# A change to a kernel

A Trainium2 kernel in raw Bass. Each change is traced through the code before it is run; then its result is given, and at the end why.

## The inputs

From the reference program:

~~~python
kernel_name = 'mk_xattn_ffn_d4_seqx_r4_09db22'
~~~

The reference program's inputs, by name, type and shape:

~~~text
x: float32 [4, 512, 256]
ctx_1024: float32 [4, 64, 256]
L0_xattn_Wq: float32 [256, 256]
L0_xattn_bq: float32 [256]
L0_xattn_Wkv: float32 [256, 512]
L0_xattn_bkv: float32 [512]
L0_xattn_Wo: float32 [256, 256]
L0_xattn_bo: float32 [256]
L0_ffn_router_w: float32 [256, 8]
L0_ffn_gate_proj: float32 [8, 256, 704]
L0_ffn_up_proj: float32 [8, 256, 704]
L0_ffn_down_proj: float32 [8, 704, 256]
L1_xattn_fm_w: float32 [16, 16]
L1_xattn_fm_b: float32 [16]
L1_xattn_fc_w: float32 [256, 512]
L1_xattn_fc_b: float32 [256]
L1_ffn_w_ln1: float32 [256]
L1_ffn_w_ln2: float32 [256]
L1_ffn_W_kvd: float32 [256, 64]
L1_ffn_W_qd: float32 [256, 64]
L1_ffn_W_ku: float32 [64, 128]
L1_ffn_W_qu: float32 [64, 128]
L1_ffn_W_vu: float32 [64, 256]
L1_ffn_W_ropeq: float32 [64, 128]
L1_ffn_W_ropek: float32 [256, 128]
L1_ffn_W_o: float32 [256, 256]
L1_ffn_Wg_s: float32 [256, 256]
L1_ffn_Wu_s: float32 [256, 256]
L1_ffn_Wd_s: float32 [256, 256]
L1_ffn_Wg_r: float32 [7, 256, 256]
L1_ffn_Wu_r: float32 [7, 256, 256]
L1_ffn_Wd_r: float32 [7, 256, 256]
L1_ffn_W_router: float32 [256, 7]
L1_ffn_routing_bias: float32 [7]
L2_ffn_w_gate: float32 [704, 256]
L2_ffn_w_up: float32 [704, 256]
L2_ffn_w_down: float32 [256, 704]
L3_xattn_w_q: float32 [256, 256]
L3_xattn_b_q: float32 [256]
L3_xattn_w_k: float32 [256, 256]
L3_xattn_b_k: float32 [256]
L3_xattn_w_v: float32 [256, 256]
L3_xattn_b_v: float32 [256]
L3_xattn_w_o: float32 [256, 256]
L3_xattn_b_o: float32 [256]
L3_ffn_Wg: float32 [256, 8]
L3_ffn_W1: float32 [8, 256, 512]
L3_ffn_W2: float32 [8, 256, 512]
L3_ffn_W3: float32 [8, 512, 256]
~~~

## The kernel

This version passes the check below. Parts that the changes do not touch are left out, as marked.

~~~python
import itertools
from contextlib import ExitStack
import numpy as np
import concourse.bass as bass
from concourse import mybir
ALU = mybir.AluOpType
ACT = mybir.ActivationFunctionType
F32 = mybir.dt.float32
BF16 = mybir.dt.bfloat16
I32 = mybir.dt.int32
U32 = mybir.dt.uint32
AX_X = mybir.AxisListType.X
P = 128
B, S, D = 4, 512, 256
T = B * S // P
TB = S // P
KC = D // P
L = 64
H, HD = 16, 16
# ... lines 20 to 23 left out
NE = 8
TOP = 2
LN_EPS, RMS_EPS, L2_EPS = 1e-5, 1e-5, 1e-12
NEG = -1.0e30
FP4_BLOCK = 16
class Layout:
# ... lines 30 to 44 left out
    def order(self, centred=False):
# ... lines 46 to 50 left out
HALVES = Layout(NE, P // 2)
QUARTERS = Layout(NE - 1, P // 4)
ROUTED = HALVES.blocks
# ... lines 54 to 56 left out
def _constants():
    p = np.arange(P)
    parts = {
# ... lines 60 to 68 left out
        "spread": ((p[:, None, None] % 32) == 2 * np.arange(4)[None, :, None] + np.arange(2 * HD)[None, None, :] // HD).reshape(P, -1),
        "iota8": np.tile(np.arange(NE), (P, 1)),
        "full": np.tile(np.arange(T) * P, (P, 1)),
        "iotab": np.tile(np.arange(ROUTED), (P, 1)),
        "tri9": np.tile((np.arange(NE)[None, :] < np.arange(NE + 1)[:, None]).ravel(), (P, 1)),
# ... lines 74 to 81 stand in the diff
        "quarters": np.tile(QUARTERS.units(), (P, 1)),
        "iota64": np.tile(np.arange(L), (P, 1)),
    }
    r = p // H
    inv = np.float32(1.0) / np.float32(10000.0) ** (np.arange(0, HH, 2, dtype=np.float32) / np.float32(HH))
# ... lines 87 to 89 left out
    at = 0
# ... lines 91 to 93 left out
    return np.concatenate([np.asarray(v, np.float32) for v in parts.values()], axis=1)
def positive(n):
    return not isinstance(n, int) or n > 0
def within(n, count):
    return n if isinstance(n, int) else n.with_bounds(min_val=0, max_val=count - 1)
class Semaphores:
# ... lines 100 to 106 left out
    def __call__(self, name):
        self.made.append(self.nc.alloc_semaphore(f"{self.tag}_{name}"))
        return self.made[-1]
def bcast(ap, axis, n):
    ap = ap.unsqueeze(axis)
    shape = list(ap.shape)
    shape[axis] = n
    return ap.broadcast_to(shape)
# ... lines 115 to 118 left out
def build(nc, ctx, ins, out):
    def sb(name, shape, dt=F32):
        return ctx.enter_context(nc.sbuf_tensor(name, shape, dt))
    consts = sb("consts", [P, ins["consts"].shape[1]])
    def const(k):
        return consts[:, CONST[k][0]:CONST[k][1]]
# ... lines 125 to 127 left out
    xn = sb("xn", [P, T, D])
# ... lines 129 to 135 left out
    causal_h = sb("causal_h", [P, P], BF16)
    before_h, ones_h = sb("before_h", [P, P], BF16), sb("ones_h", [P, P], BF16)
# ... lines 138 to 154 stand in the diff
    loads = []
    def matrix(name, n_in, n_out):
        t = sb(f"w_{name}", [P, n_in // P, n_out])
        loads.append((t[:], ins[name].rearrange("(k p) n -> p k n", p=P)))
        return t
    def rows(name, n_in, n_out):
        t = sb(f"w_{name}", [n_in, n_out])
        loads.append((t[:], ins[name]))
        return t
# ... lines 164 to 186 left out
    w.q3, w.k3, w.v3, w.o3 = (matrix(f"L3_xattn_w_{k}T", D, D) for k in "qkvo")
# ... lines 188 to 209 left out
        at = h % 4 * 2 * HD + h // 4 * HD
# ... lines 211 to 223 left out
        sem = Semaphores(nc, st, "p")
# ... lines 225 to 262 left out
                nc.vector.tensor_copy(before_h[:], const("before")).then_inc(prep, 1)
# ... lines 264 to 286 left out
    def stay_busy(to, count):
        columns = to.shape[-1] // P
        for _ in range(count):
            nc.tensor.matmul(to.rearrange("p (a c) -> p a c", c=P), ident_h[:], bcast(ones_h[:], 1, columns), start=True, stop=True)
    def normalise(tag, x, xn, rms_weight=None, router=None, stats=None, stats_of_xn=None, arriving=None, early=(), rows=None):
# ... lines 292 to 509 left out
            banks = {n: [ps(f"{n}{j}", [P, S]) for j in range(2)] for n in ("sc", "pt", "ob")}
# ... lines 511 to 810 left out
    def cross_attention_turned(tag, wq, wk, wv, wo, bq, bk, bv, bo, loads=(), arriving=None, counted_already=False):
        ROWS = 4
        R = P // ROWS
        UT = 2
        U = UT * P
# ... lines 816 to 1128 left out
    def latent_attention(tag, x):
        PARTS = 3
        Q_PARTS, K_PARTS = (0, 1, 0, 1, 1, 2, 0, 2), (0, 1, 1, 2, 0, 1, 2, 0)
        RUNS = ((0, 2), (2, 4), (4, 6), (6, 7), (7, 8))
        SIDE = 4
# ... lines 1134 to 1137 left out
        with ExitStack() as st:
# ... lines 1139 to 1142 left out
            parts = nc.dram_tensor(f"{tag}_parts", [2, B, PARTS * HD, H, S], BF16, kind="Internal").ap()
# ... lines 1144 to 1153 left out
            with ExitStack() as s2:
# ... lines 1155 to 1160 left out
                split = [s2.enter_context(nc.sbuf_tensor(f"{tag}p_split{n}", [P, 2, PARTS, S], BF16)) for n in range(2)]
# ... lines 1162 to 1302 left out
            with ExitStack() as s2:
                sem2 = Semaphores(nc, s2, f"{tag}a")
                ps2 = lambda n, s: s2.enter_context(nc.psum_tensor(f"{tag}a_{n}", s, F32))
                tmp2 = lambda n, s: s2.enter_context(nc.sbuf_tensor(f"{tag}a_{n}", s, F32))
                half = lambda n, s: s2.enter_context(nc.sbuf_tensor(f"{tag}a_{n}", s, BF16))
                ORDER = (3, 1, 2, 0)
                FLAT = 2 * SIDE * S // P
# ... lines 1310 to 1328 left out
                sums_rows, rc_rows = (nc.dram_tensor(f"{tag}_{n}", [2, SIDE, S], F32, kind="Internal").ap() for n in ("sums", "rc"))
# ... lines 1330 to 1563 left out
    def experts(tag, layer, x, wr, w_gate, w_up, w_down, F, rms_weight=None, shared=None, bias=None, outer=None,
# ... lines 1565 to 1567 left out
        NB = lay.blocks
        into = x if outer is None else outer
        with ExitStack() as st:
# ... lines 1571 to 1574 left out
            token = tmp("token", [P, ROUTED], U32)
# ... lines 1576 to 1603 left out
    class SummedBlocks:
        def __init__(self, st, tag, x, w_gate, w_up, w_down, F, E):
            self.w_gate, self.w_up, self.F, self.E = w_gate, w_up, F, E
            self.xb = [st.enter_context(nc.sbuf_tensor(f"{tag}k_xb{j}", [P, D], F32)) for j in range(2)]
            self.wgu = [st.enter_context(nc.sbuf_tensor(f"{tag}k_wgu0", [P, KC, 2 * F], F32))]
# ... lines 1609 to 1616 stand in the diff
            homes = [inner, xn, xnT] if self.FC > 4 else [inner, xnT]
# ... lines 1618 to 1636 left out
    class SharedExpert:
        def __init__(self, st, tag, w_gate, w_up, w_down, F, into, fills, kept):
            self.FC, self.into, self.fills, self.kept, self.tag = F // P, into, fills, kept, tag
            FC = self.FC
# ... lines 1641 to 1686 left out
        def hidden(self, dve, b):
            dve.wait_ge(self.sg_done, b + 1)
            dve.wait_ge(self.up_made, b + 1)
            if b >= 2:
                dve.wait_ge(self.y_made, b * 2 - 2)
            for f in range(self.FC):
                last = nc.vector.tensor_tensor(self.hT[b % 2][:, f, :], self.up[:, f, :], self.sg[:, f, :], ALU.mult)
            last.then_inc(self.h_done, 1)
        def add(self, dve, b):
            for g in range(2):
                dve.wait_ge(self.y_made, b * 2 + g + 1)
                tiles = slice(b * TB + g * 2, b * TB + g * 2 + 2)
                nc.vector.tensor_tensor(self.into[:, tiles, :], self.yp[g][:], self.into[:, tiles, :], ALU.add).then_inc(self.added, 1)
    def route(tag, lp, E, wt, slot, owner, token, bias, x, outer, beside=None, plan=None, lay=None, first_rows=None):
        NB = lay.blocks
        with ExitStack() as st:
            sem = Semaphores(nc, st, f"{tag}r")
            tmp = lambda n, s, dt=F32: st.enter_context(nc.sbuf_tensor(f"{tag}r_{n}", s, dt))
            ps = lambda n, s: st.enter_context(nc.psum_tensor(f"{tag}r_{n}", s, F32))
# ... lines 1706 to 1708 left out
            both, base, pick = tmp("both", [P, T, NE], BF16), tmp("base", [P, T, NE]), [tmp(f"pick{k}", [P, T, NE]) for k in range(TOP)]
# ... lines 1710 to 1716 left out
            diff, tot = tmp("diff", [P, T]), tmp("tot", [P, T])
            small = ps("small", [P, S])
            rank = small[:, 0:T * NE].rearrange("p (t e) -> p t e", e=NE)
            count = small[:, T * NE:(T + 1) * NE]
            found = small[:, (T + 1) * NE:(T + 1) * NE + 2 * NB].rearrange("p (n b) -> p n b", n=2)
            place_i, place, at_i, at = ([tmp(f"{n}{k}", [P, T], dt) for k in range(TOP)] for n, dt in (
                ("place_i", U32), ("place", F32), ("at_i", U32), ("at", F32)))
            place_hot = [tmp(f"place_hot{k}", [P, T, P], BF16) for k in range(TOP)]
            at_hot = [tmp(f"at_hot{k}", [P, T, NB]) for k in range(TOP)]
# ... lines 1726 to 1735 stand in the diff
                beside.banks(st)
                summed = sem("summed")
            routed = sem("routed")
            sent, hot, token_made = sem("sent"), sem("hot"), sem("token")
            lg_done, prob_done, max_done, idx_done, step, ranked, counted, weighed = (sem(n) for n in (
                "lgd", "prob", "max", "idx", "step", "rank", "count", "wt"))
            with nc.Block() as block:
                @block.tensor
                def _(pe):
# ... lines 1745 to 1765 left out
                    if beside is None:
                        stay_busy(idle[:], 44)
                    pe.wait_ge(hot, 3 * TOP)
                    for t in range(T):
                        for k in range(TOP):
                            last = nc.tensor.matmul(found, place_hot[k][:, t, :], numbers[k][:, t, :, :],
# ... lines 1772 to 1778 stand in the diff
                            beside.down(pe, b)
                @block.sync
                def _(sp):
                    sp.dma_start(x_rows[0:T * P, :].rearrange("(t p) d -> p t d", p=P), xn[:]).then_inc(sent, 16)
                    if plan is not None:
                        if plan.LEFT:
                            sp.dma_start(x_rows[T * P:, :].rearrange("(t p) d -> p t d", p=P), xn[:, 0:2, :]).then_inc(sent, 16)
                            sp.wait_ge(left_cleared, 1)
# ... lines 1787 to 1790 left out
                        if plan.LEFT:
# ... lines 1792 to 1801 stand in the diff
                        sp.wait_ge(summed, 1)
# ... lines 1803 to 1806 left out
                def _(pool):
                    if plan is not None and plan.LEFT:
                        plan.clear_left(left_cleared)
                        pool.wait_ge(left_cleared, 1)
                    if outer is not None:
# ... lines 1812 to 1821 stand in the diff
                        for n in range(2):
# ... lines 1823 to 1829 stand in the diff
                                .then_inc(rows_in[n], 16)
                @block.scalar
                def _(act):
                    if bias is not None:
                        act.wait_ge(lg_done, 2)
                        nc.scalar.activation(lg[:, :, 0:E], lb[:, :, 0:E], ACT.Sigmoid).then_inc(prob_done, 1)
# ... lines 1836 to 1839 left out
                                beside.silu(act, b)
# ... lines 1841 to 1852 stand in the diff
                        nc.vector.tensor_tensor(lb[:, :, 0:E], lp[:, :, 0:E], bcast(bias[:], 1, T), ALU.add).then_inc(lg_done, 1)
                        dve.wait_ge(prob_done, 1)
                    else:
                        nc.vector.tensor_copy(lg[:], lp[:, :, 0:NE]).then_inc(lg_done, 1)
# ... lines 1857 to 1870 left out
                    if bias is None:
                        nc.vector.tensor_tensor(diff[:], m8[:, :, 0], m8[:, :, 1], ALU.subtract).then_inc(weighed, 1)
# ... lines 1873 to 1950 left out
                    if beside is not None:
                        dve.wait_ge(summed, 1)
# ... lines 1953 to 1957 left out
                    for k in range(TOP):
                        nc.vector.tensor_scalar(numbers[k][:, :, 1, :], at_hot[k][:], const("place"), None, ALU.mult)\
                            .then_inc(hot, 1)
# ... lines 1961 to 1966 stand in the diff
                        dve.wait_ge(step, 31)
                        nc.vector.scalar_tensor_tensor(token_f[:], found[:, 0, :], float(P), token_p[:], ALU.mult, ALU.add)\
                            .then_inc(step, 1)
# ... lines 1970 to 2000 stand in the diff
                        for b in (2, 3):
                            beside.add(dve, b)
    def blocks(tag, F, lay, owner, token, plan, rounds=None, result=None):
        assert F % P in (0, P // 2)
        FC, FULL, LEFT = plan.FC, plan.FULL, plan.LEFT
        NB, HALF = lay.blocks, lay.unit
        PIECES = [(slice(0, P), slice(0, FULL))] + ([(slice(0, LEFT), slice(FULL, FC))] if LEFT else [])
        BANK = 2 * D
        order = lay.order(centred=True)
# ... lines 2010 to 2016 left out
        with ExitStack() as st:
            sem = Semaphores(nc, st, f"{tag}b")
            tmp = lambda n, s: st.enter_context(nc.sbuf_tensor(f"{tag}b_{n}", s, F32))
            ps = lambda n, s: st.enter_context(nc.psum_tensor(f"{tag}b_{n}", s, F32))
# ... lines 2021 to 2023 left out
            sg = tmp("sg", [P, FC, P])
# ... lines 2025 to 2028 left out
            BANKS = -(-FC // 4) * 4
# ... lines 2030 to 2045 stand in the diff
            with nc.Block() as block:
                @block.sync
                def _(sp):
                    for k in range(1, len(block_of)):
                        if k >= plan.HELD:
                            sp.wait_ge(up_made, block_of[k - plan.HELD] + 1)
                        plan.load_gate_up(sp, owner, owner_of[k], k % plan.HELD)
                    for j in range(2):
                        sp.wait_ge(rows_summed[j], 16 * summed[j])
                    if result is not None:
                        rows = result.rearrange("b s d -> (b s) d")
                        PARTS = 4
                        part = lambda ap, g: ap[g * T * P // PARTS:(g + 1) * T * P // PARTS, :].rearrange("(p r) d -> p (r d)", p=P)
                        for g in range(PARTS):
                            sp.dma_start(part(rows, g), part(y_sum, g)).then_inc(written, 16)
                        sp.wait_ge(written, 16 * PARTS)
                @block.gpsimd
                def _(pool):
                    def fetch(n):
                        pool.wait_ge(x_turned, n - 1)
# ... lines 2066 to 2077 stand in the diff
                            if block_n == n:
                                if i:
# ... lines 2080 to 2097 stand in the diff
                        pe.wait_ge(rows_in[n % 2], 16 * (before[n % 2] + n // 2 + 1))
                        for k in range(KC):
                            last = nc.tensor.transpose(xp[:, k, :], xb[n % 2][:, k * P:(k + 1) * P], ident)
                        last.then_inc(x_turned, 1)
                    def product(at, chunks, dst, n, done):
# ... lines 2103 to 2115 left out
                        last.then_inc(done, 1)
                    def gate(n):
# ... lines 2118 to 2205 left out
                def _(dve):
                    def copy_rows(n):
                        dve.wait_ge(x_turned, n + 1)
                        nc.vector.tensor_copy(xT[n % 2][:], xp[:]).then_inc(x_copied, 1)
                    def hidden(n):
                        dve.wait_ge(sg_done, n + 1)
                        dve.wait_ge(up_made, n + 1)
                        if is_mixed(n):
                            last = nc.vector.tensor_tensor(h[:, 0:FULL * P], flat(up)[:, 0:FULL * P], flat(sg)[:, 0:FULL * P], ALU.mult)
                            if LEFT:
                                last = nc.vector.tensor_tensor(h[:, FULL * P:F], flat(gp)[:, F:F + LEFT], flat(sg)[:, FULL * P:F], ALU.mult)
                        else:
                            for rows, chunks in PIECES:
                                from_up = up[rows, chunks, :] if chunks.start == 0 else gp[P - LEFT:P, chunks, :]
                                last = nc.vector.tensor_tensor(hT[n % 2][rows, chunks, :], from_up, sg[rows, chunks, :], ALU.mult)
# ... lines 2221 to 2227 stand in the diff
                    for j in range(2 if LEFT else 0):
                        nc.vector.memset(hT[j][LEFT:P, FULL, :], 0.0).then_inc(padded, 1)
# ... lines 2230 to 2239 left out
    def kept_blocks(tag, wgu, wd, kept, F, lay, experts_n, owner, token, xb):
        FC, NB, PER = F // P, lay.blocks, lay.per
        order = lay.order()
        is_mixed = lambda n: order[n] >= lay.full
        mixed_at = [n for n in range(NB) if is_mixed(n)]
        with ExitStack() as st:
            sem = Semaphores(nc, st, f"{tag}b")
            tmp = lambda n, s: st.enter_context(nc.sbuf_tensor(f"{tag}b_{n}", s, F32))
            ps = lambda n, s: st.enter_context(nc.psum_tensor(f"{tag}b_{n}", s, F32))
            xT, h, hT, yb = ([tmp(f"{n}{j}", m) for j in range(2)] for n, m in (
                ("xT", [P, KC, P]), ("h", [P, F]), ("hT", [P, FC, P]), ("yb", [P, D])))
            sg = [tmp(f"sg{j}", [P, F]) for j in range(2)]
            gu, yp = [ps(f"gu{j}", [P, 2 * F]) for j in range(2)], [ps(f"yp{j}", [P, 2, D]) for j in range(2)]
            xp, hp = ps("xp", [P, 2 * KC, P]), ps("hp", [P, 2 * FC, P])
            before = list(blocks_before)
# ... lines 2255 to 2261 left out
                sem(n) for n in ("xt", "xc", "gu", "sg", "h", "ht", "hc", "ymade", "yc"))
            with nc.Block() as block:
# ... lines 2264 to 2384 left out
                def _(dve):
# ... lines 2386 to 2390 left out
                    def hidden(n):
                        dve.wait_ge(sg_done, n + 1)
                        if n >= 2:
                            dve.wait_ge(h_turned, n - 1)
                        nc.vector.tensor_tensor(h[n % 2][:], gu[n % 2][:, F:2 * F], sg[n % 2][:], ALU.mult).then_inc(h_done, 1)
                    def copy_out(n):
# ... lines 2397 to 2399 left out
                        nc.vector.tensor_copy(yb[n % 2][:], yp[n % 2][:, 0, :]).then_inc(y_copied, 1)
# ... lines 2401 to 2410 left out
    EXPONENT = 0x7F800000
# ... lines 2412 to 2457 stand in the diff
        if free is not None:
            pool.wait_ge(*free)
        pool.wait_ge(steps, count)
        nc.gpsimd.tensor_tensor(v3(dst), v3(a[:, 0:n]), bcast(sc[:, 0:n // FP4_BLOCK], 2, FP4_BLOCK), ALU.mult).then_inc(result, 1)
    def quantise_buffers(tmp, n):
        return [tmp(f"q{n}_{k}", [P, n if k > 2 else n // FP4_BLOCK]) for k in range(5)]
    class Fp4Weights:
# ... lines 2465 to 2495 left out
        def load(self, sp):
            F, FULL = self.F, self.FULL
# ... lines 2498 to 2504 left out
        def round(self, dve, i):
            chunk = self.rows[:, bass.ds(i, 1), :].rearrange("p a d -> p (a d)")
# ... lines 2507 to 2513 stand in the diff
                    pe.wait_ge(self.quantised, self.CHUNKS)
# ... lines 2515 to 2531 left out
    def lookup_and_feed_forward(tag, layer, wt, slot, NB, F, weights):
        FC, FW = weights.FC, weights.FW
        FM, FT = 512, F - 512
        gT, uT, dT = weights.gate, weights.up, weights.down
        with ExitStack() as st:
            sem = Semaphores(nc, st, tag)
            tmp = lambda n, s, dt=F32: st.enter_context(nc.sbuf_tensor(f"{tag}_{n}", s, dt))
            ps = lambda n, s: st.enter_context(nc.psum_tensor(f"{tag}_{n}", s, F32))
# ... lines 2540 to 2543 left out
            sim, m8, i8, i8f = tmp("sim", [P, T, L]), tmp("m8", [P, T, 8]), tmp("i8", [P, T, 8], U32), tmp("i8f", [P, T])
            oh, ohT = tmp("oh", [P, T, L]), tmp("ohT", [L, TB, P])
            second6 = tmp("st6", [P, T, 6])
            moments, root, rstd, shift = ([tmp(f"{n}{k}", s) for k in range(2)] for n, s in (
# ... lines 2548 to 2554 stand in the diff
            xp, hp = hx[:, 2:4, :], [hp0[:], hx[:, 0:2, :]]
            cp, sp_, hot_bank = cb[0][:].rearrange("p (k b l) -> p k b l", k=KC, b=B), \
                cb[0][:, 0:TB * L].rearrange("p (t l) -> p t l", l=L), cb[1][0:L, :].rearrange("l (t q) -> l t q", q=P)
            groups = [list(range(g, min(g + 4, FC))) for g in range(0, FC, 4)]
            NG = len(groups)
            used, counted, turned, copied, summed, c_rooted, c_step, c_turned, c_copied, step, sim_made, scaled, max_done, idx_done, \
                num_done, hot, hot_turned, hot_copied, picked, added, recounted = (sem(n) for n in (
                    "used", "cnt", "turned", "copied", "sum", "crt", "cstep", "ct", "cc", "step", "sim", "sc", "max", "idx",
                    "num", "hot", "ht", "hc", "p", "added", "recnt"))
# ... lines 2564 to 2572 stand in the diff
            gathered_in.update({n: (n + 10,) for n in range(2, T - 10)})
            looked_up_in = {4 * b - 4: b for b in range(1, B)}
            added_in = {4 * b - 3: b for b in range(1, B)}
# ... lines 2576 to 2582 stand in the diff
                @block.gpsimd
                def _(pool):
                    def gather(t):
                        for n in range(t * TOP, (t + 1) * TOP):
                            if n >= RING:
# ... lines 2588 to 2597 stand in the diff
                    gather(TB)
# ... lines 2599 to 2602 left out
                    pool.wait_ge(added, 2)
# ... lines 2604 to 2619 stand in the diff
                        act.wait_ge(aggregated[0], (b + 1) * TB)
                        nc.scalar.activation(root[0][:, span(b)], moments[0][:, span(b), 1], ACT.Sqrt, bias=eps[:, 0:1]).then_inc(rooted[0], 1)
                        nc.scalar.activation(root_v[:, span(b)], moments[0][:, span(b), 1], ACT.Sqrt, scale=float(D)).then_inc(rooted[0], 1)
# ... lines 2623 to 2698 left out
                def _(dve):
# ... lines 2700 to 2748 left out
                    def hidden(n):
                        dve.wait_ge(sg_done, n + 1)
                        dve.wait_ge(up_made, n + 1)
                        nc.vector.tensor_tensor(h[:, FM:F], tails[:, 1, :], sg[:, FM:F], ALU.mult)
                        nc.vector.tensor_tensor(h[:, 0:FM], up[:], sg[:, 0:FM], ALU.mult).then_inc(h_done, 1)
                        dve.wait_ge(h_done, n + 1)
# ... lines 2755 to 2765 left out
                    nc.vector.tensor_reduce(ssc[:], sqc[:], AX_X, ALU.add).then_inc(summed, 1)
# ... lines 2767 to 2771 left out
                    nc.vector.tensor_tensor(cn[:], ctx_tok[:], bcast(ric[:], 2, D), ALU.mult).then_inc(c_step, 1)
# ... lines 2773 to 2783 left out
                    invert(0, 1)
# ... lines 2785 to 2791 stand in the diff
                        for t in gathered_in.get(n, ()):
                            gather_add(t)
                        if n in added_in:
                            add_context(added_in[n])
# ... lines 2796 to 2804 stand in the diff
                            add(n - 2)
# ... lines 2806 to 2956 left out
    up = a.pop("L0_ffn_up_proj")
    left = up.shape[-1] % P
# ... lines 2959 to 2975 left out
~~~

## The check

Each version is built for the chip and then run in the instruction-level simulator with its race detector on. The run must end, and the outputs must be finite and agree with the reference within bounds. A version can fail by a data race, a semaphore race, a deadlock, NaN or inf, wrong values, a read of memory that it has not written, or a refusal by the build. The simulator fills memory that was never written with NaN and refuses most reads of bytes that still belong to an earlier tile.

## Change 1, to the kernel above

~~~diff
--- before.py
+++ after.py
@@ -74,8 +74,7 @@
         "iota128": np.tile(np.arange(P), (P, 1)),
         "tiles": np.tile(np.arange(T), (P, 1)),
         "place": p[:, None],
-        "pair0": np.tile(np.arange(T) * TOP + 2, (P, 1)),
-        "pair1": np.tile(np.arange(T) * TOP + 3, (P, 1)),
+        "tiles1": np.tile(np.arange(T) + 1, (P, 1)),
         "spare_row": p[:, None] + P * (np.arange(ROUTED)[None, :] % 2) + (T + 1) * P,
         "halves": np.tile(HALVES.units(), (P, 1)),
         "aside": p[:, None] + T * P,
@@ -138,17 +137,14 @@
     x_rows = nc.dram_tensor("x_rows", [(T + 2) * P, D], F32, kind="Internal").ap()
     y_slots = nc.dram_tensor("y_slots", [SLOTS, D], F32, kind="Internal").ap()
     y_sum = nc.dram_tensor("y_sum", [(T + 2) * P, D], F32, kind="Internal").ap()
-    PAIRS_HELD = TOP * T + 2
-    w_pairs = nc.dram_tensor("w_pairs", [P * PAIRS_HELD, 1], F32, kind="Internal").ap()
     RING = 16
     pool_sem = lambda n: ctx.enter_context(nc.semaphore(n))
     weights_loaded = [ctx.enter_context(nc.semaphore(f"weights_loaded{n}")) for n in range(2)]
     rows_in = [pool_sem(f"rows_in{j}") for j in range(2)]
     rows_got = [pool_sem(f"rows_got{r}") for r in range(RING)]
     rows_out = [pool_sem(f"rows_out{j}") for j in range(2)]
-    weight_in = [pool_sem(f"weight_in{j}") for j in range(2)]
     rows_summed = [pool_sem(f"rows_summed{j}") for j in range(2)]
-    blocks_before, weights_before, summed_before = [0, 0], [0, 0], [0, 0]
+    blocks_before, summed_before = [0, 0], [0, 0]
     class Small:
         pass
     w = Small()
@@ -1609,8 +1605,6 @@
             sem = Semaphores(nc, st, f"{tag}k")
             self.HELD = 3
             self.start_written, self.kept, self.gu_in = sem("start"), sem("kept"), [sem(f"guin{j}") for j in range(self.HELD)]
-            self.weight_of = st.enter_context(nc.sbuf_tensor(f"{tag}k_weight_of", [P, PAIRS_HELD], F32))
-            self.pair = st.enter_context(nc.sbuf_tensor(f"{tag}k_pair", [P, ROUTED], U32))
             self.weight = st.enter_context(nc.sbuf_tensor(f"{tag}k_weight", [P, ROUTED], F32))
             self.send = st.enter_context(nc.sbuf_tensor(f"{tag}k_send", [P, HALVES.owners], U32))
             self.FC, self.LEFT, self.FULL = -(-F // P), F % P, F // P
@@ -1726,10 +1720,16 @@
             numbers = [tmp(f"numbers{k}", [P, T, 2, NB], BF16) for k in range(TOP)]
             token_p, token_f = tmp("token_p", [P, NB]), tmp("token_f", [P, NB])
             if plan is not None:
-                spare_row, pair_f, row_f = tmp("spare_row", [P, NB]), tmp("pair_f", [P, NB]), tmp("row_f", [P, NB])
-                pair_i, tile_i, tile_f = tmp("pair_i", [P, NB], U32), tmp("tile_i", [P, NB], U32), tmp("tile_f", [P, NB])
+                spare_row, row_f = tmp("spare_row", [P, NB]), tmp("row_f", [P, NB])
+                weights = tmp("weights", [P, T, TOP])
+                weight_left = [tmp(f"weight_left{i}", [P, T, TOP]) for i in range(2)]
+                weight_part = [tmp(f"weight_part{i}", [P, T, TOP], BF16) for i in range(3)]
+                weight_hot = [tmp(f"weight_hot{k}", [P, T, 3, NB], BF16) for k in range(TOP)]
+                at_weights = (T + 1) * NE + 2 * NB
+                found_weight = small[:, at_weights:at_weights + 3 * NB].rearrange("p (i b) -> p i b", i=3)
+                parted, weighted, weight_made = sem("parted"), sem("weighted"), sem("weight")
                 away, apart = tmp("away", [P, lay.mixed]), tmp("apart", [P, lay.mixed, lay.per])
-                tabled, left_cleared = sem("tabled"), sem("left")
+                left_cleared = sem("left")
             if beside is None:
                 idle = ps("idle", [P, S])
             else:
@@ -1772,7 +1772,13 @@
                                                     start=(t + k == 0), stop=(t == T - 1 and k == TOP - 1))
                     last.then_inc(token_made, 1)
                     if plan is not None:
-                        stay_busy(idle[:], 16)
+                        pe.wait_ge(weighted, 3 * TOP)
+                        for t in range(T):
+                            for k in range(TOP):
+                                last = nc.tensor.matmul(found_weight, place_hot[k][:, t, :], weight_hot[k][:, t, :, :],
+                                                        start=(t + k == 0), stop=(t == T - 1 and k == TOP - 1))
+                        last.then_inc(weight_made, 1)
+                        stay_busy(idle[:], 10)
                     if beside is not None:
                         beside.up_product(pe, 3)
                         for b in (2, 3):
@@ -1792,10 +1798,6 @@
                             sp.wait_ge(sent, 32)
                             for dst, source in plan.late[0]:
                                 sp.dma_start(dst, source).then_inc(plan.kept, 16)
-                        sp.wait_ge(tabled, 1)
-                        sp.wait_ge(weighed, 3)
-                        sp.dma_start(w_pairs.rearrange("(p n) a -> p (n a)", p=P), plan.weight_of[:]).then_inc(tabled, 16)
-                        sp.wait_ge(tabled, 17)
                     if beside is not None:
                         for dst, source in beside.fills[0]:
                             sp.dma_start(dst, source).then_inc(beside.kept, 16)
@@ -1812,10 +1814,24 @@
                         last = nc.gpsimd.tensor_tensor(outer[:], outer[:], x[:], ALU.add)
                         if beside is not None:
                             last.then_inc(summed, 1)
+                    if plan is not None:
+                        pool.wait_ge(weighed, 3)
+                        nc.gpsimd.tensor_copy(weight_part[0][:], weights[:]).then_inc(parted, 1)
+                        for i in range(2):
+                            pool.wait_ge(parted, i * 2 + 1)
+                            nc.gpsimd.tensor_tensor(weight_left[i][:], (weights, weight_left[0])[i][:], weight_part[i][:], ALU.subtract)\
+                                .then_inc(parted, 1)
+                            pool.wait_ge(parted, i * 2 + 2)
+                            nc.gpsimd.tensor_copy(weight_part[i + 1][:], weight_left[i][:]).then_inc(parted, 1)
                     pool.wait_ge(step, 30)
                     for k in range(TOP):
-                        nc.gpsimd.tensor_tensor(numbers[k][:, :, 0, :], at_hot[k][:], bcast(const("tiles" if plan is None else f"pair{k}"), 2, NB), ALU.mult)\
+                        nc.gpsimd.tensor_tensor(numbers[k][:, :, 0, :], at_hot[k][:], bcast(const("tiles" if plan is None else "tiles1"), 2, NB), ALU.mult)\
                             .then_inc(hot, 1)
+                    if plan is not None:
+                        pool.wait_ge(parted, 5)
+                        for i in range(3):
+                            nc.gpsimd.tensor_tensor(weight_hot[1][:, :, i, :], at_hot[1][:], bcast(weight_part[i][:, :, 1], 2, NB), ALU.mult)\
+                                .then_inc(weighted, 1)
                     if first_rows is not None:
                         pool.wait_ge(routed, 1)
                         pool.wait_ge(sent, 16)
@@ -1823,7 +1839,7 @@
                             pool.indirect_dma_start(first_rows[n][:], None, x_rows, bass.IndirectOffsetOnAxis(ap=token[:, n:n + 1], axis=0))\
                                 .then_inc(rows_in[n], 16)
                     if plan is not None:
-                        pool.wait_ge(routed, 2)
+                        pool.wait_ge(routed, 1)
                         pool.wait_ge(sent, 32 if plan.LEFT else 16)
                         for n in range(2):
                             pool.indirect_dma_start(plan.xb[n][:], None, x_rows, bass.IndirectOffsetOnAxis(ap=token[:, n:n + 1], axis=0))\
@@ -1841,12 +1857,10 @@
                     else:
                         act.wait_ge(weighed, 1)
                         for k in range(TOP):
-                            nc.scalar.activation(plan.weight_of[:].rearrange("p (t k) -> p t k", k=TOP)[:, 1:, k], diff[:], ACT.Sigmoid,
+                            nc.scalar.activation(weights[:, :, k], diff[:], ACT.Sigmoid,
                                                  scale=(1.0, -1.0)[k]).then_inc(weighed, 1)
                 @block.vector
                 def _(dve):
-                    if plan is not None:
-                        nc.vector.memset(plan.weight_of[:, 0:TOP], 0.0).then_inc(tabled, 1)
                     if E < NE:
                         nc.vector.memset(lg[:], NEG).then_inc(lg_done, 1)
                     if bias is not None:
@@ -1961,6 +1975,11 @@
                     if beside is not None:
                         beside.hidden(dve, 2)
                         beside.add(dve, 1)
+                    if plan is not None:
+                        dve.wait_ge(parted, 5)
+                        for i in range(3):
+                            nc.vector.tensor_tensor(weight_hot[0][:, :, i, :], at_hot[0][:], bcast(weight_part[i][:, :, 0], 2, NB), ALU.mult)\
+                                .then_inc(weighted, 1)
                     dve.wait_ge(token_made, 1)
                     if plan is None:
                         nc.vector.tensor_copy(token_p[:], found[:, 1, :]).then_inc(step, 1)
@@ -1970,31 +1989,23 @@
                         dve.wait_ge(step, 32)
                         nc.vector.tensor_copy(token[:, 0:NB], token_f[:]).then_inc(routed, 1)
                     else:
-                        nc.vector.tensor_copy(pair_i[:], found[:, 0, :]).then_inc(step, 1)
                         nc.vector.tensor_copy(token_p[:], found[:, 1, :]).then_inc(step, 1)
                         nc.vector.scalar_tensor_tensor(spare_row[:], found[:, 0, :], 0.0, const("spare_row")[:, 0:NB], ALU.is_equal, ALU.mult)\
                             .then_inc(step, 1)
                         dve.wait_ge(step, 31)
-                        nc.vector.tensor_scalar(tile_i[:], pair_i[:], 1, None, ALU.logical_shift_right).then_inc(step, 1)
-                        dve.wait_ge(step, 32)
-                        nc.vector.scalar_tensor_tensor(pair_f[:], token_p[:], float(PAIRS_HELD), found[:, 0, :], ALU.mult, ALU.add)\
-                            .then_inc(step, 1)
+                        nc.vector.scalar_tensor_tensor(token_f[:], found[:, 0, :], float(P), token_p[:], ALU.mult, ALU.add).then_inc(step, 1)
+                        dve.wait_ge(step, 33)
+                        nc.vector.scalar_tensor_tensor(row_f[:], token_f[:], -float(P), spare_row[:], ALU.add, ALU.add).then_inc(step, 1)
                         dve.wait_ge(step, 34)
-                        nc.vector.tensor_copy(tile_f[:], tile_i[:]).then_inc(step, 1)
-                        dve.wait_ge(step, 35)
-                        nc.vector.tensor_copy(plan.pair[:, 0:NB], pair_f[:]).then_inc(routed, 1)
-                        dve.wait_ge(step, 36)
-                        nc.vector.scalar_tensor_tensor(token_f[:], tile_f[:], float(P), token_p[:], ALU.mult, ALU.add).then_inc(step, 1)
-                        dve.wait_ge(step, 37)
-                        nc.vector.scalar_tensor_tensor(row_f[:], token_f[:], -float(P), spare_row[:], ALU.add, ALU.add).then_inc(step, 1)
-                        dve.wait_ge(step, 38)
+                        nc.vector.tensor_copy(token[:, 0:NB], row_f[:]).then_inc(routed, 1)
                         nc.vector.tensor_scalar(away[:], row_f[:, lay.full:], const("aside"), None, ALU.subtract).then_inc(laid, 1)
                         nc.vector.tensor_copy(plan.send[:, 0:lay.full], row_f[:, 0:lay.full])
-                        nc.vector.tensor_copy(token[:, 0:NB], row_f[:]).then_inc(routed, 1)
                         dve.wait_ge(laid, 16)
                         nc.vector.tensor_tensor(apart[:], bcast(away[:], 2, lay.per), bcast(const("parity"), 1, lay.mixed), ALU.mult)\
                             .then_inc(laid, 1)
                         dve.wait_ge(laid, 17)
+                        dve.wait_ge(weight_made, 1)
+                        nc.vector.tensor_reduce(plan.weight[:, 0:NB], found_weight.rearrange("p i b -> p b i"), AX_X, ALU.add)
                         nc.vector.tensor_scalar(plan.send[:, lay.full:], apart[:].rearrange("p m u -> p (m u)"), const("aside"), None, ALU.add)
                     if beside is not None:
                         beside.hidden(dve, 3)
@@ -2030,16 +2041,15 @@
             gp, up, hp = (ps(n, [P, BANKS, P]) for n in ("gp", "up", "hp"))
             xp, yp = ps("xp", [P, KC, P]), ps("yp", [P, D])
             flat = lambda t: t[:].rearrange("p f c -> p (f c)")
-            before, earlier, summed = list(blocks_before), list(weights_before), list(summed_before)
+            before, summed = list(blocks_before), list(summed_before)
             sent = []
             for n in range(NB):
                 for at in lay.owner_at(order[n]):
                     summed[n % 2] += 1
                     sent.append((n, at, rows_summed[n % 2], 16 * summed[n % 2]))
             all_sent = lambda n: [s for s in sent if s[0] == n][-1][2:]
-            for counts in (blocks_before, weights_before):
-                counts[0] += (NB + 1) // 2
-                counts[1] += NB // 2
+            blocks_before[0] += (NB + 1) // 2
+            blocks_before[1] += NB // 2
             summed_before[:] = summed
             x_turned, x_copied, gate_made, up_made, sg_done, h_done, h_turned, h_copied, y_made, y_copied, padded, mixed_ready, written = (
                 sem(n) for n in ("xt", "xc", "gate", "up", "sg", "h", "ht", "hc", "ymade", "yc", "padded", "mixed", "written"))
@@ -2066,12 +2076,6 @@
                         pool.indirect_dma_start(xb[n % 2][:], None, x_rows,
                                                 bass.IndirectOffsetOnAxis(ap=token[:, order[n]:order[n] + 1], axis=0))\
                             .then_inc(rows_in[n % 2], 16)
-                    def fetch_weight(n):
-                        if n >= 2:
-                            pool.wait_ge(y_copied, n - 1)
-                        at = slice(order[n], order[n] + 1)
-                        pool.indirect_dma_start(plan.weight[:, at], None, w_pairs,
-                                                bass.IndirectOffsetOnAxis(ap=plan.pair[:, at], axis=0)).then_inc(weight_in[n % 2], 16)
                     def send(n):
                         pool.wait_ge(y_copied, n + 1)
                         for i, (block_n, at, done, value) in enumerate(sent):
@@ -2080,18 +2084,13 @@
                                     pool.wait_ge(*sent[i - 1][2:])
                                 pool.indirect_dma_start(y_sum, bass.IndirectOffsetOnAxis(ap=plan.send[:, at:at + 1], axis=0), yb[n % 2][:],
                                                         None, compute_op=ALU.add).then_inc(done, 16)
-                    fetch_weight(0)
-                    fetch_weight(1)
                     pool.wait_ge(plan.start_written, 16 * len(plan.start))
                     for n in range(2, NB):
                         fetch(n)
                         if n >= 4:
                             send(n - 4)
-                            fetch_weight(n - 2)
                     for n in range(NB - 4, NB):
                         send(n)
-                        if n + 2 < NB:
-                            fetch_weight(n + 2)
                 @block.tensor
                 def _(pe):
                     def turn_rows(n):
@@ -2221,7 +2220,6 @@
                         last.then_inc(h_done, 1)
                     def weigh_out(n):
                         dve.wait_ge(y_made, n + 1)
-                        dve.wait_ge(weight_in[n % 2], 16 * (earlier[n % 2] + n // 2 + 1))
                         if n >= 2:
                             dve.wait_ge(*all_sent(n - 2))
                         nc.vector.tensor_scalar(yb[n % 2][:], yp[:], plan.weight[:, order[n]:order[n] + 1], None, ALU.mult).then_inc(y_copied, 1)
@@ -2412,46 +2410,61 @@
     SIXTH = float(np.float32(1.0) / np.float32(6.0))
     SIXTH_UP = float(np.nextafter(np.nextafter(np.float32(SIXTH), np.float32(1.0)), np.float32(1.0)))
     QUANT_STEPS = 9
-    def quantise(dve, jobs, done, base):
-        J = len(jobs)
+    LEFT_STEPS = 7
+    def quantise(dve, jobs):
         v3 = lambda ap: ap.rearrange("p (b i) -> p b i", i=FP4_BLOCK)
         parts = []
-        for dst, src, n, (am, sc, rc, a, mg), result, before in jobs:
+        for (dst, src, n, (am, sc, rc, a, mg), result, before), done, base, rounded in jobs:
             nb = n // FP4_BLOCK
-            parts.append((am[:, 0:nb], sc[:, 0:nb], rc[:, 0:nb], a[:, 0:n], mg[:, 0:n], v3(src), v3(dst), result, before))
-        def after(j, step):
-            dve.wait_ge(done, base + J * (step - 1) + j + 1)
-        for am, sc, rc, a, mg, src, dst, result, before in parts:
+            parts.append((am[:, 0:nb], sc[:, 0:nb], rc[:, 0:nb], a[:, 0:n], mg[:, 0:n], v3(src), v3(dst), result, before, done, base, rounded))
+        to_round = [part for part in parts if part[-1]]
+        def after(done, base, step):
+            dve.wait_ge(done, base + step)
+        for am, sc, rc, a, mg, src, dst, result, before, done, base, rounded in parts:
+            if not rounded and positive(before - 1):
+                dve.wait_ge(result, before - 1)
             nc.vector.tensor_reduce(am, src, AX_X, ALU.max, apply_absolute_value=True).then_inc(done, 1)
-        for j, (am, sc, rc, a, mg, src, dst, result, before) in enumerate(parts):
-            after(j, 1)
+        for am, sc, rc, a, mg, src, dst, result, before, done, base, rounded in parts:
+            after(done, base, 1)
             nc.vector.tensor_scalar(rc, am, SIXTH_UP, 1e-12, ALU.mult, ALU.max).then_inc(done, 1)
-        for am, sc, rc, a, mg, src, dst, result, before in parts:
-            if before is not None and positive(before):
+        for am, sc, rc, a, mg, src, dst, result, before, done, base, rounded in parts:
+            if rounded and before is not None and positive(before):
                 dve.wait_ge(result, before)
             nc.vector.tensor_scalar(sc, am, SIXTH, 1e-12, ALU.mult, ALU.max).then_inc(done, 1)
-        for j, (am, sc, rc, a, mg, src, dst, result, before) in enumerate(parts):
-            after(j, 2)
+        for am, sc, rc, a, mg, src, dst, result, before, done, base, rounded in parts:
+            after(done, base, 2)
             nc.vector.reciprocal(rc, rc).then_inc(done, 1)
-        for j, (am, sc, rc, a, mg, src, dst, result, before) in enumerate(parts):
-            after(j, 4)
+        for am, sc, rc, a, mg, src, dst, result, before, done, base, rounded in parts:
+            after(done, base, 4)
             nc.vector.tensor_tensor(v3(a), src, bcast(rc, 2, FP4_BLOCK), ALU.mult).then_inc(done, 1)
-        for j, (am, sc, rc, a, mg, src, dst, result, before) in enumerate(parts):
-            after(j, 5)
+        for am, sc, rc, a, mg, src, dst, result, before, done, base, rounded in parts:
+            after(done, base, 5)
             nc.vector.tensor_scalar(mg.bitcast(U32), a.bitcast(U32), EXPONENT, None, ALU.bitwise_and).then_inc(done, 1)
-        for j, (am, sc, rc, a, mg, src, dst, result, before) in enumerate(parts):
-            after(j, 6)
+        for am, sc, rc, a, mg, src, dst, result, before, done, base, rounded in parts:
+            after(done, base, 6)
             nc.vector.tensor_scalar(mg, mg, 1.0, HALVES_OF_ONE, ALU.max, ALU.mult).then_inc(done, 1)
-        for j, (am, sc, rc, a, mg, src, dst, result, before) in enumerate(parts):
-            after(j, 7)
+        for am, sc, rc, a, mg, src, dst, result, before, done, base, rounded in to_round:
+            after(done, base, 7)
             nc.vector.tensor_tensor(a, a, mg, ALU.add).then_inc(done, 1)
-        for j, (am, sc, rc, a, mg, src, dst, result, before) in enumerate(parts):
-            after(j, 8)
+        for am, sc, rc, a, mg, src, dst, result, before, done, base, rounded in to_round:
+            after(done, base, 8)
             nc.vector.tensor_tensor(a, a, mg, ALU.subtract).then_inc(done, 1)
-        for j, (am, sc, rc, a, mg, src, dst, result, before) in enumerate(parts):
+        for am, sc, rc, a, mg, src, dst, result, before, done, base, rounded in to_round:
             if before is None:
-                after(j, 9)
+                after(done, base, 9)
                 nc.vector.tensor_tensor(dst, v3(a), bcast(sc, 2, FP4_BLOCK), ALU.mult).then_inc(result, 1)
+    def round_on_pool(pool, job, scales, count, free, rounding):
+        dst, src, n, (am, sc, rc, a, mg), result, before = job
+        v3 = lambda ap: ap.rearrange("p (b i) -> p b i", i=FP4_BLOCK)
+        base = before * 2
+        pool.wait_ge(scales, count)
+        nc.gpsimd.tensor_tensor(a, a, mg, ALU.add).then_inc(rounding, 1)
+        pool.wait_ge(rounding, base + 1)
+        nc.gpsimd.tensor_tensor(a, a, mg, ALU.subtract).then_inc(rounding, 1)
+        pool.wait_ge(rounding, base + 2)
+        if free is not None:
+            pool.wait_ge(*free)
+        nc.gpsimd.tensor_tensor(v3(dst), v3(a), bcast(sc[:, 0:n // FP4_BLOCK], 2, FP4_BLOCK), ALU.mult).then_inc(result, 1)
     def scale_rounded(pool, job, steps, count, free):
         dst, src, n, (am, sc, rc, a, mg), result, before = job
         v3 = lambda ap: ap.rearrange("p (b i) -> p b i", i=FP4_BLOCK)
@@ -2507,7 +2520,7 @@
             dve.wait_ge(self.loaded, 16 * 5)
             if positive(i):
                 dve.wait_ge(self.quantised, i)
-            quantise(dve, [(chunk, chunk, D, self.bufs, self.quantised, None)], self.steps, i * QUANT_STEPS)
+            quantise(dve, [((chunk, chunk, D, [b[:] for b in self.bufs], self.quantised, None), self.steps, i * QUANT_STEPS, True)])
         def turn(self, pe, lo, hi):
             for n, (m, parts, dst) in list(enumerate(self.jobs))[lo:hi]:
                 if n == 0:
@@ -2548,7 +2561,9 @@
                 ("moments", [P, T, 2]), ("root", [P, T]), ("rstd", [P, T]), ("shift", [P, T])))
             xq, xT, sg, h, hq, hT = tmp("xq", [P, D]), tmp("xT", [P, KC, P]), tmp("sg", [P, F]), tmp("h", [P, F]), \
                 tmp("hq", [P, FC * P]), tmp("hT", [P, FC, P])
-            x_bufs, h_bufs = quantise_buffers(tmp, D), quantise_buffers(tmp, F)
+            h_bufs = [b[:] for b in quantise_buffers(tmp, F)]
+            x_scales = [[tmp(f"x_{n}{j}", [P, D // FP4_BLOCK])[:] for n in ("am", "sc", "rc")] for j in range(2)]
+            x_rounded = [[tmp(f"x_{n}{j}", [P, D])[:] for n in ("a", "mg")] for j in range(2)]
             cb = [ps(f"cb{j}", [P, S]) for j in range(2)]
             gp, up, tails, hp0, hx, yp = ps("gp", [P, FM]), ps("up", [P, FM]), ps("tails", [P, 2, FT]), ps("hp", [P, 4, P]), \
                 ps("hx", [P, 4, P]), ps("yp", [P, D])
@@ -2564,9 +2579,9 @@
             aggregated, rooted, inverted, shifted, xn_ready = ([sem(f"{n}{k}") for k in range(2)] for n in (
                 "agg", "root", "inv", "shift", "xn"))
             padded = sem("padded")
-            x_steps, h_steps, both_steps, x_quant, x_turned, x_copied, tail_made, gate_made, up_made, sg_tail, sg_done, h_done, h_quant, \
+            x_steps, h_steps, x_rounding, x_quant, x_turned, x_copied, tail_made, gate_made, up_made, sg_tail, sg_done, h_done, h_quant, \
                 h_turned, h_copied, y_made, y_added = (sem(n) for n in (
-                    "xs", "hs", "bs", "xq", "xt", "xc", "tail", "gate", "up", "sgt", "sg", "h", "hq", "ft", "fc", "y", "ya"))
+                    "xs", "hs", "xr", "xq", "xt", "xc", "tail", "gate", "up", "sgt", "sg", "h", "hq", "ft", "fc", "y", "ya"))
             tiles = lambda b: range(b * TB, (b + 1) * TB)
             span = lambda b: slice(b * TB, (b + 1) * TB)
             gathered_in = {0: (8, 9), 1: (10, 11)}
@@ -2576,7 +2591,7 @@
             applied_in = {4 * b - 6: b for b in range(2, B)}
             turned_in = {4 * b - 5: b for b in range(2, B)}
             def rows_job(n):
-                return (xq[:], xn[:, n, :], D, x_bufs, x_quant, n)
+                return (xq[:], xn[:, n, :], D, x_scales[n % 2] + x_rounded[n % 2], x_quant, n)
             def hidden_job(n):
                 return (hq[:, 0:F], h[:], F, h_bufs, h_quant, n)
             with nc.Block() as block:
@@ -2588,10 +2603,10 @@
                                 pool.wait_ge(used, n - RING + 1)
                             pool.indirect_dma_start(got[:, n % RING, :], None, y_slots[0:NB * P, :], bass.IndirectOffsetOnAxis(
                                 ap=slot[n % TOP][:, n // TOP:n // TOP + 1], axis=0)).then_inc(rows_got[n % RING], 16)
-                    def rows(n, steps, count):
-                        scale_rounded(pool, rows_job(n), steps, count, (x_turned, n) if n else None)
-                    def hidden(n, steps, count):
-                        scale_rounded(pool, hidden_job(n), steps, count, (h_turned, n * NG) if n else None)
+                    def rows(n):
+                        round_on_pool(pool, rows_job(n), x_steps, (n + 1) * LEFT_STEPS, (x_turned, n) if n else None, x_rounding)
+                    def hidden(n):
+                        scale_rounded(pool, hidden_job(n), h_steps, (n + 1) * QUANT_STEPS, (h_turned, n * NG) if n else None)
                     for t in range(TB):
                         gather(t)
                     pool.wait_ge(turned, 1)
@@ -2604,16 +2619,16 @@
                     gather(2 * TB)
                     gather(2 * TB + 1)
                     for n in range(2):
-                        rows(n, x_steps, (n + 1) * QUANT_STEPS)
+                        rows(n)
                     gather(2 * TB + 2)
                     gather(2 * TB + 3)
                     for n in range(T - 2):
-                        hidden(n, both_steps, (n + 1) * 2 * QUANT_STEPS - 1)
-                        rows(n + 2, both_steps, (n + 1) * 2 * QUANT_STEPS)
+                        rows(n + 2)
+                        hidden(n)
                         if n < TB:
                             gather(3 * TB + n)
                     for n in (T - 2, T - 1):
-                        hidden(n, h_steps, (n - T + 3) * QUANT_STEPS)
+                        hidden(n)
                 @block.scalar
                 def _(act):
                     def roots(b):
@@ -2785,7 +2800,7 @@
                     lengths(1)
                     for n in range(2):
                         dve.wait_ge(xn_ready[1], n + 1)
-                        quantise(dve, [rows_job(n)], x_steps, n * QUANT_STEPS)
+                        quantise(dve, [(rows_job(n), x_steps, n * LEFT_STEPS, False)])
                     for n in range(T):
                         if n in looked_up_in:
                             find(looked_up_in[n])
@@ -2796,9 +2811,10 @@
                         hidden(n)
                         if n + 2 < T:
                             dve.wait_ge(xn_ready[1], n + 3)
-                            quantise(dve, [hidden_job(n), rows_job(n + 2)], both_steps, n * 2 * QUANT_STEPS)
+                            quantise(dve, [(hidden_job(n), h_steps, n * QUANT_STEPS, True),
+                                           (rows_job(n + 2), x_steps, (n + 2) * LEFT_STEPS, False)])
                         else:
-                            quantise(dve, [hidden_job(n)], h_steps, (n - T + 2) * QUANT_STEPS)
+                            quantise(dve, [(hidden_job(n), h_steps, n * QUANT_STEPS, True)])
                         if n >= 3:
                             statistics(n - 3)
                         if n >= 2:
~~~

### Trace

1. Hunks in order.
- Constants: `pair0`, `pair1` go; `tiles1` = tile + 1 arrives.
- `w_pairs`, `PAIRS_HELD`, `weight_in`, `weights_before` go, as do `weight_of` and `pair`; `plan.weight` stays.
- route buffers: `weights`, `weight_left`, `weight_part`, `weight_hot`; `found_weight` is a new slice of PSUM `small`; semaphores `parted`, `weighted`, `weight_made`.
- PE: 32 more matmuls into `found_weight`, fewer busy ones.
- SP: the table store and its waits go.
- Pool: splits the weights into three bf16 parts, builds `weight_hot[1]`; `routed` wait 2 becomes 1.
- ACT: sigmoid goes to `weights`.
- DVE: builds `weight_hot[0]`, a shorter row computation, reduces `found_weight` to `plan.weight`.
- blocks: weight fetches and their wait go.
- quantise: per-job semaphores, rows rounded on Pool, row buffers doubled, Pool order changed to `rows(n + 2)` then `hidden(n)`.

2. Is the row arithmetic the same? The old pair value was 2t+2 or 2t+3, shifted right by one to t+1. `tiles1` supplies t+1 directly. An occupied place gives (t+1)*128 + p - 128 = 128t + p; an empty place has 0 and receives `spare_row`, which includes (T+1)*128, minus 128. This is unchanged. The value 16 is exact in bf16.

3. `step` on DVE: starting at 30, `token_p` makes 31, `spare_row` 32, `token_f` 33, `row_f` 34. `wait_ge(step, 31)` covers `token_p`; 33 covers `token_f` and `spare_row`; 34 covers `row_f`. `routed` now receives one increment, and both consumers wait for 1. `laid` still runs 16, 17. These counts close.

4. `parted` on Pool: copy 1, wait 1, subtract 2, wait 2, copy 3, wait 3, subtract 4, wait 4, copy 5. Both users wait for 5. `weighed` is 1 from DVE plus 2 from ACT, and Pool waits for 3, so both columns of `weights` are written. Three bf16 parts keep about 24 bits of the weight, so accuracy is adequate. Pool operands are all SBUF.

5. Could route deadlock? Pool waits `weighed` 3 before `step` 30; DVE increments `weighed` from `diff`, earlier in its stream, and does not wait for `parted` until after its own `hot` operations. PE waits `hot` 6, then `weighted` 6, which is three from Pool and three from DVE. DVE waits `weight_made` only after its own three. No cycle in the printed lines.

6. Shape of the new PSUM slice: T*NE = 128, so `found` starts at 136, and `found_weight` at 136 + 2*NB with 3*NB columns. `small` is [P, 512] fp32, exactly one 2 KiB bank. The end, 136 + 5*NB, fits for NB up to 75. The product is legal: bf16 place one-hots against a [P, 3, NB] operand. So `found` and `found_weight` lie in one bank, over all 128 partitions.

7. Does the new group's `start=(t + k == 0)` harm `found`? The Trainium skill's PSUM page says the first matmul clears the written bits of the bank and not data. The `found` group is issued completely before it, so no partial sum is lost. Values survive.

8. Are DVE's reads of `found` ordered before PE's new writes to that bank? PE order: the last `found` matmul increments `token_made`; then `pe.wait_ge(weighted, 3 * TOP)`; then 32 matmuls into `found_weight`. DVE order: three `weight_hot[0]` products with `.then_inc(weighted, 1)`; then `dve.wait_ge(token_made, 1)`; then `tensor_copy(token_p[:], found[:, 1, :])`, `spare_row` from `found[:, 0, :]`, and `token_f` from `found[:, 0, :]`. All three reads come after DVE's last contribution to `weighted`. Pool's three contributions depend on `parted` and `step`, not on those reads. Thus `weighted` can be 6 while DVE has not begun the first read, and nothing makes PE wait for steps 31 to 33.

9. Consequence of step 8: after `token_made`, DVE reads columns 136 onward while PE may write columns 136 + 2*NB onward of the same bank and quadrants. The skill's PSUM page states that disjoint columns of one bank and quadrant still collide, with no arbitration, and that reads then return wrong data. Only a late Pool product could keep them apart in time; no semaphore does. The old code at this place ran `stay_busy(idle[:], 16)` into another tensor, so the overlap is new.

10. DVE's later read of `found_weight` waits `weight_made` 1, so it follows the last matmul. `plan.weight` is then read by `weigh_out` in the following block. Whether unseen lines still name `weight_of` or `pair` cannot be seen.

11. quantise per job: 1 am, 2 rc, 3 sc, 4 reciprocal, 5 a, 6 and 7 mg; then 8, 9 for rounded jobs. The waits 1, 2, 4, 5, 6, 7, 8 match. Rows use base 7n, and Pool waits 7(n+1): n = 0 waits 7, n = 15 waits 112. Hidden uses base 9n and Pool waits 9(n+1). Fp4Weights keeps nine steps with `before` None, and `not rounded` guards `before - 1`.

12. Double buffers: job n waits `x_quant` n-1, meaning job n-2 has been scaled; it owns the same n%2 set. For n = 2 the wait is 1, for n = 15 it is 14. `x_rounding` goes 2n+1, 2n+2, Pool alone increments it. Sound.

13. Pool now issues `rows(n + 2)` before `hidden(n)`. It waits `x_turned` n+2, the turn of tile n+1. If PE turned tile n+1 only after turning hidden n, this would lock; PE's loop is left out, so this stays open.

14. Weighing: counts, arithmetic and buffers close. The ranked fault is the unordered PE write to `small` beside DVE's reads of `found`, a bank conflict under every value of the data as far as semaphores go. A lock from step 13 is possible but unseen. The forecast is a race report over PSUM in `route`, with some chance that the detector looks only at bytes or that timing keeps the two apart.

Verdict before the run: it fails with a data race (chance of passing: 36 in 100).

### Result

The version failed with a data race.

~~~text
PsumBankConflict: PSUM bank conflict (core 0): DVE READ(e0r_small) and the earlier PE WRITE(e0r_small) both use PSUM bank 1, partitions 0-31, and nothing orders them: the earlier instruction is PE instruction #956 and engine DVE is only synchronized with PE instructions through #937.
Prior Instruction I-2015 :  PE Matmult out=[dt.float32@e0r_small_set+208:[[512, 128], [1, 108]]] in=[dt.bfloat16@e0r_weight_hot0_set+972:[[1728, 128], [1, 108]], dt.bfloat16@e0r_place_hot0_set+1152:[[2048, 128], [1, 128]]] start_tensor_calc=False stop_tensor_calc=False tile_size=(128, 128) tile_position=(0, 0) 
Current Instruction I-2226 : DVE TensorCopy wait:S[e0r_token]>=1 out=[dt.float32@e0r_token_p_set:[[36, 128], [1, 36]]] in=[dt.float32@e0r_small_set+172:[[512, 128], [1, 36]]]  update:S[e0r_step]++1
~~~

## Trying a fix

Steps 8 and 9 found it. With NB = 36, PE #956 writes `found_weight` at column 208 while the DVE copy reads `found` at 172, both in bank 1; DVE is synchronised only through #937. PE must wait for `step` 33, which covers all three reads.

~~~diff
--- before.py
+++ after.py
@@ -1774,4 +1774,5 @@
                     if plan is not None:
                         pe.wait_ge(weighted, 3 * TOP)
+                        pe.wait_ge(step, 33)
                         for t in range(T):
                             for k in range(TOP):
~~~

Count 33 needs the `token_p`, `spare_row` and `token_f` reads, and `row_f` cannot raise `step` before 33 is reached. DVE waits for `weight_made` only afterwards, so the new wait closes no cycle. The later reduction already waits for the new group. What remains is a fault hidden until now: the exchanged Pool order of step 13, whose PE loop is left out, or a left-out use of a removed buffer. Passing is likely. Chance of passing: 85 in 100.

The patched version passed the check.

The run confirms that ordering PE's second group after DVE's three reads of `found` clears the report and exposes no deadlock; it was not run on a chip. "PE must wait for `step` 33" is too strong: moving DVE's `weight_hot[0]` products after those reads, or a bank of its own for `found_weight` if PSUM has one free, would by the printed lines also do. The patch cures the fault and gives up the overlap of these matmuls with those reads.

## Why change 1 failed

The rule, from the Trainium skill's PSUM page: TensorE writing and VectorE reading one bank × quadrant need an order between them, even at disjoint columns. Before the change, PE issued only busy matmuls into `idle`, another tensor, after the `found` group, so DVE could read `found` with no further wait on PE's side. A chip would be harmed whenever the accesses overlap: the page gives wrong data and an error. The chip was not run.

The trace in hindsight. Steps 8 and 9 decided it, and both hold. Step 9's "Only a late Pool product could keep them apart in time" fits the printed lines: of the six increments of `weighted`, DVE's three come before its reads.

Recounted and sound: 136 + 5*NB with NB = 36 ends at 316 of 512 columns, so step 6's fit was right, but fitting in the bank was no protection.

Step 13 rested on PE's left-out loop, step 10 on unseen names. The patched version keeps those hunks and passed, which settles both for the simulator's build and run.

To carry over. When new matmuls write a PSUM bank and quadrant that VectorE or ScalarE also accesses, check that a semaphore orders those accesses against the matmuls, or use another bank, since disjoint columns of one bank and quadrant still collide.
